# Sharing the layer-norm statistics of the prologue between the Vector and Scalar engines, with the first projections moved one block earlier

A Trainium2 kernel in raw Bass, reviewed for correctness before it was run.

## The reference

~~~python
import numpy as np
import jax
import jax.numpy as jnp
def _softmax(x, axis=-1):
    return jax.nn.softmax(x, axis=axis)
def _gelu(x):
    return jax.nn.gelu(x, approximate=True)
def _silu(x):
    return jax.nn.silu(x)
def _sigmoid(x):
    return jax.nn.sigmoid(x)
def _layernorm(x, axis=-1, eps=1e-05):
    m = jnp.mean(x, axis=axis, keepdims=True)
    v = jnp.var(x, axis=axis, keepdims=True)
    return (x - m) / jnp.sqrt(v + eps)
def _scatter_add(tgt, idx, src, axis=0):
    return tgt.at[idx].add(src)
def _segment_sum(src, seg, n):
    return jax.ops.segment_sum(src, seg, n)
kernel_name = 'mk_recurrent_d1_jaxref_r4_53a5fc'
def setup_inputs(seed: int=0):
    np.random.seed(seed)
    _w = jnp.asarray
    def _L0_attn_setup():
        import jax, jax.numpy as jnp
        import numpy as np
        B, S, HID = (2, 512, 512)
        H, D, K = (16, 128, 4)
        ROPE_BASE = 1000000.0
        EPS_NORM = 1e-06
        def _silu(u):
            return u * jax.nn.sigmoid(u)
        def _causal_dwconv(x_bsc, w_ck):
            C, Kw = w_ck.shape
            y = jax.lax.conv_general_dilated(x_bsc.transpose(0, 2, 1), w_ck[:, None, :], (1,), [(Kw - 1, 0)], dimension_numbers=('NCH', 'OIH', 'NCH'), feature_group_count=C)
            return y.transpose(0, 2, 1)
        def _lag(u, s):
            if s == 0:
                return u
            pad = [(0, 0), (s, 0)] + [(0, 0)] * (u.ndim - 2)
            return jnp.pad(u, pad)[:, :u.shape[1]]
        key = jax.random.key(seed)
        ks = jax.random.split(key, 12)
        p = lambda k, shape: jax.random.normal(k, shape, jnp.float32) * 0.02
        x = jax.random.normal(ks[0], (B, S, HID), jnp.float32)
        return {'x': x, 'Wq': p(ks[1], (HID, H * D)), 'Wk': p(ks[2], (HID, H * D)), 'Wv': p(ks[3], (HID, H * D)), 'Wz': p(ks[4], (HID, H * D)), 'Wa': p(ks[5], (HID, H)), 'Wb': p(ks[6], (HID, H)), 'conv_q_w': p(ks[7], (H * D, K)), 'conv_k_w': p(ks[8], (H * D, K)), 'conv_v_w': p(ks[9], (H * D, K)), 'norm_w': jnp.ones((H * D,), jnp.float32), 'Wout': p(ks[10], (H * D, HID))}
    _L0_attn_in = _L0_attn_setup()
    def _L0_ffn_setup():
        import jax, jax.numpy as jnp
        import numpy as np
        @jax.custom_vjp
        def ste_sign(x):
            return jnp.sign(x)
        def _ste_fwd(x):
            return (jnp.sign(x), None)
        def _ste_bwd(_, g):
            return (g,)
        ste_sign.defvjp(_ste_fwd, _ste_bwd)
        D_MODEL = 512
        D_HIDDEN = 2048
        key = jax.random.key(seed)
        k_x, k_up, k_dn = jax.random.split(key, 3)
        x = jax.random.normal(k_x, (2, 512, D_MODEL), dtype=jnp.float32)
        up_weight = jax.random.normal(k_up, (D_HIDDEN, D_MODEL), dtype=jnp.float32) * 0.02
        down_weight = jax.random.normal(k_dn, (D_MODEL, D_HIDDEN), dtype=jnp.float32) * 0.02
        up_scale = jnp.ones((D_HIDDEN,), dtype=jnp.float32)
        down_scale = jnp.ones((D_MODEL,), dtype=jnp.float32)
        output_scale = jnp.ones((1,), dtype=jnp.float32)
        return {'x': x, 'up_weight': up_weight, 'down_weight': down_weight, 'up_scale': up_scale, 'down_scale': down_scale, 'output_scale': output_scale}
    _L0_ffn_in = _L0_ffn_setup()
    _d = {'L0_attn_x': _L0_attn_in['x'], 'L0_attn_Wq': _L0_attn_in['Wq'], 'L0_attn_Wk': _L0_attn_in['Wk'], 'L0_attn_Wv': _L0_attn_in['Wv'], 'L0_attn_Wz': _L0_attn_in['Wz'], 'L0_attn_Wa': _L0_attn_in['Wa'], 'L0_attn_Wb': _L0_attn_in['Wb'], 'L0_attn_conv_q_w': _L0_attn_in['conv_q_w'], 'L0_attn_conv_k_w': _L0_attn_in['conv_k_w'], 'L0_attn_conv_v_w': _L0_attn_in['conv_v_w'], 'L0_attn_norm_w': _L0_attn_in['norm_w'], 'L0_attn_Wout': _L0_attn_in['Wout'], 'L0_ffn_up_weight': _L0_ffn_in['up_weight'], 'L0_ffn_down_weight': _L0_ffn_in['down_weight'], 'L0_ffn_up_scale': _L0_ffn_in['up_scale'], 'L0_ffn_down_scale': _L0_ffn_in['down_scale'], 'L0_ffn_output_scale': _L0_ffn_in['output_scale']}
    _x0 = _d['L0_attn_x']
    _d['L0_attn_x'] = jax.random.normal(jax.random.fold_in(jax.random.key(seed), 1), (1, 2048, 512), dtype=_x0.dtype)
    del _x0
    return _d
def reference(L0_attn_x, L0_attn_Wq, L0_attn_Wk, L0_attn_Wv, L0_attn_Wz, L0_attn_Wa, L0_attn_Wb, L0_attn_conv_q_w, L0_attn_conv_k_w, L0_attn_conv_v_w, L0_attn_norm_w, L0_attn_Wout, L0_ffn_up_weight, L0_ffn_down_weight, L0_ffn_up_scale, L0_ffn_down_scale, L0_ffn_output_scale):
    def _L0_attn_ref(x, Wq, Wk, Wv, Wz, Wa, Wb, conv_q_w, conv_k_w, conv_v_w, norm_w, Wout):
        import jax, jax.numpy as jnp
        import numpy as np
        B, S, HID = (2, 512, 512)
        H, D, K = (16, 128, 4)
        ROPE_BASE = 1000000.0
        EPS_NORM = 1e-06
        def _silu(u):
            return u * jax.nn.sigmoid(u)
        def _causal_dwconv(x_bsc, w_ck):
            C, Kw = w_ck.shape
            y = jax.lax.conv_general_dilated(x_bsc.transpose(0, 2, 1), w_ck[:, None, :], (1,), [(Kw - 1, 0)], dimension_numbers=('NCH', 'OIH', 'NCH'), feature_group_count=C)
            return y.transpose(0, 2, 1)
        def _lag(u, s):
            if s == 0:
                return u
            pad = [(0, 0), (s, 0)] + [(0, 0)] * (u.ndim - 2)
            return jnp.pad(u, pad)[:, :u.shape[1]]
        Bc, Sc, _ = x.shape
        q = _silu(x @ Wq)
        k = _silu(x @ Wk)
        v = _silu(x @ Wv)
        z = x @ Wz
        a = x @ Wa
        b = x @ Wb
        q = _causal_dwconv(q, conv_q_w)
        k = _causal_dwconv(k, conv_k_w)
        v = _causal_dwconv(v, conv_v_w)
        q = q.reshape(Bc, Sc, H, D)
        k = k.reshape(Bc, Sc, H, D)
        v = v.reshape(Bc, Sc, H, D)
        inv = 1.0 / ROPE_BASE ** (jnp.arange(0, D, 2, dtype=jnp.float32) / D)
        fr = jnp.arange(Sc, dtype=jnp.float32)[:, None] * inv[None, :]
        cos = jnp.concatenate([jnp.cos(fr), jnp.cos(fr)], -1)[None, :, None, :]
        sin = jnp.concatenate([jnp.sin(fr), jnp.sin(fr)], -1)[None, :, None, :]
        def rot_half(u):
            u1, u2 = jnp.split(u, 2, axis=-1)
            return jnp.concatenate([-u2, u1], axis=-1)
        q = q * cos + rot_half(q) * sin
        k = k * cos + rot_half(k) * sin
        q = q / jnp.maximum(jnp.linalg.norm(q, axis=-1, keepdims=True), 1e-12)
        k = k / jnp.maximum(jnp.linalg.norm(k, axis=-1, keepdims=True), 1e-12)
        scale = 1.0 / D ** 0.5
        out = jnp.zeros_like(v)
        for s in range(K):
            k_s = _lag(k, s)
            v_s = _lag(v, s)
            a_s = _lag(a, s)
            attn = jnp.einsum('bshd,bshd->bsh', q, k_s) * scale
            gate = jax.nn.sigmoid(a_s * b)
            out = out + (attn * gate)[..., None] * v_s
        out = out.reshape(Bc, Sc, H * D)
        rms = jax.lax.rsqrt(jnp.mean(out * out, axis=-1, keepdims=True) + EPS_NORM)
        out = out * rms * norm_w * _silu(z)
        return out @ Wout
    def _L0_ffn_ref(x, up_weight, down_weight, up_scale, down_scale, output_scale):
        import jax, jax.numpy as jnp
        import numpy as np
        @jax.custom_vjp
        def ste_sign(x):
            return jnp.sign(x)
        def _ste_fwd(x):
            return (jnp.sign(x), None)
        def _ste_bwd(_, g):
            return (g,)
        ste_sign.defvjp(_ste_fwd, _ste_bwd)
        D_MODEL = 512
        D_HIDDEN = 2048
        up_w = ste_sign(up_weight)
        down_w = ste_sign(down_weight)
        hidden = jnp.einsum('bsd,hd->bsh', x, up_w) * up_scale
        hidden = jax.nn.relu(hidden)
        out = jnp.einsum('bsh,dh->bsd', hidden, down_w) * down_scale
        return out * output_scale
    x = L0_attn_x
    xn = _layernorm(x, axis=-1)
    s = _L0_attn_ref(xn, L0_attn_Wq, L0_attn_Wk, L0_attn_Wv, L0_attn_Wz, L0_attn_Wa, L0_attn_Wb, L0_attn_conv_q_w, L0_attn_conv_k_w, L0_attn_conv_v_w, L0_attn_norm_w, L0_attn_Wout)
    g = _silu(_L0_ffn_ref(xn, L0_ffn_up_weight, L0_ffn_down_weight, L0_ffn_up_scale, L0_ffn_down_scale, L0_ffn_output_scale))
    x = x + s * g
    return x
_drawn_inputs = setup_inputs
def setup_inputs(seed=0):
    import zlib
    import numpy as np
    out = dict(_drawn_inputs(seed))
    spreads = {'L0_attn_norm_w': (1.0, 0.2),
     'L0_ffn_up_scale': (1.0, 0.2),
     'L0_ffn_down_scale': (1.0, 0.2)}
    factors = {}
    for name, (base, spread) in spreads.items():
        noise = np.random.default_rng([zlib.crc32(name.encode()), seed]).standard_normal(out[name].shape)
        drawn = base * np.exp(spread * noise) if base else spread * noise
        out[name] = jnp.asarray(drawn.astype(out[name].dtype))
    for name, factor in factors.items():
        out[name] = (out[name] * factor).astype(out[name].dtype)
    return out
~~~

## The kernel before

This version passed the check below.

Parts that the change does not touch are left out, as marked.

~~~python
import concourse.bass as bass
from concourse import mybir
from contextlib import ExitStack
def gated_recurrent_block_kernel(
    nc: bass.Bass,
    x: bass.AP,
    wq: bass.AP,
    wk: bass.AP,
    wv: bass.AP,
    wz: bass.AP,
    wa: bass.AP,
    wb: bass.AP,
    conv_q: bass.AP,
    conv_k: bass.AP,
    conv_v: bass.AP,
    norm_w: bass.AP,
    wout: bass.AP,
    up_t: bass.AP,
    down_t: bass.AP,
    up_scale: bass.AP,
    down_scale: bass.AP,
    output_scale: bass.AP,
# ... lines 23 to 26 left out
):
    fp32 = mybir.dt.float32
    f32r = mybir.dt.float32r
    ALU = mybir.AluOpType
    ACT = mybir.ActivationFunctionType
    P = 128
    S, HID = x.shape
    KT = HID // P
    HD = wq.shape[1]
    D = P
    H = HD // D
    FH = up_t.shape[1]
    FT = FH // P
    CH = 512
    G = S // CH
    BC = CH // P
    NB = S // P
    LAGS = 4
    HALO = LAGS - 1
    TAPS = 4
    BW = P + LAGS
    AB = 2 * H
    LN_EPS, RMS_EPS, NORM_FLOOR = 1e-5, 1e-6, 1e-24
    SCALE = float(D) ** -0.5
    C_ID, C_SEL, C_HALO, C_BAND, C_PER = 0, P, 2 * P, 3 * P, 3 * P + BW
    o_scratch = nc.dram_tensor("o_scratch", [HD, S], fp32).ap()
# ... lines 53 to 57 left out
    with top:
        def sb(name, shape, dt=fp32, at=top):
            return at.enter_context(nc.sbuf_tensor(name, shape, dt))
        def sem(name, at=top):
            return at.enter_context(nc.semaphore(name))
# ... lines 63 to 72 left out
        WG = 2
        up_raw = sb("up_raw", [P, 2, KT, WG * P])
        down_raw = sb("down_raw", [P, 2, WG, HID])
        up_in = [sem(f"up_in{i}") for i in range(2)]
        down_in = [sem(f"down_in{i}") for i in range(2)]
# ... lines 78 to 84 left out
        SQ_EARLY = 2 * BC
# ... lines 86 to 95 left out
        banks = [top.enter_context(nc.psum_tensor(f"bank{i}", [P, 512], fp32)) for i in range(4)]
        pair = top.enter_context(nc.psum_tensor("bank45", [P, 1024], fp32))
        banks2 = [top.enter_context(nc.psum_tensor(f"bank{i}", [P, 512], fp32)) for i in (6, 7)]
# ... lines 99 to 113 left out
def attention(nc, env):
    (fp32, f32r, ALU, ACT, P, S, HID, KT, H, D, CH, G, BC, NB, LAGS, HALO, TAPS, BW, AB, SCALE, LN_EPS,
     NORM_FLOOR, sb, sem, wait) = (
        env[n] for n in ("fp32", "f32r", "ALU", "ACT", "P", "S", "HID", "KT", "H", "D", "CH", "G", "BC", "NB",
                         "LAGS", "HALO", "TAPS", "BW", "AB", "SCALE", "LN_EPS", "NORM_FLOOR", "sb", "sem",
                         "wait"))
    (const, neg_half, x_hi, x_lo, sq_sum, ident, sel_own, sel_next, band, period, banks, pair, banks2, cw, gate0,
# ... lines 121 to 127 left out
    NC = H * G
    HALF = D // 2
    with ExitStack() as ctx:
# ... lines 131 to 140 left out
        sel_r = sb("sel_r", [P, 2, P], f32r, at=ctx)
        gate_k = sb("gate_k", [P, G, BC, LAGS], at=ctx)
        gates = sb("gates", [P, BC, LAGS], at=ctx)
        coef = sb("coef", [P, 2, BC, BW], at=ctx)
        v_tok = sb("v_tok", [P, NB, D], at=ctx)
        z_act = sb("z_act", [P, 2, CH], at=ctx)
        out_sq = sb("out_sq", [P, CH], at=ctx)
        o_buf = sb("o_buf", [P, 2, CH], at=ctx)
        bank_qv, bank_kz = banks[0], banks[1]
        bank_tqv, bank_tk = banks[2], banks[3]
        bank_out, bank_rq = banks2
        scores = pair[:, :].rearrange("p (b n) -> p b n", b=BC)[:, :, 0:BW]
        def flat(t, dims):
            return t if dims == 2 else t.rearrange("p a b -> p (a b)" if dims == 3 else "p a b c -> p (a b c)")
        homes = (flat(up_raw[:, :, :, :], 4), flat(down_raw[:, :, :, :], 4), flat(v_tok[:, :, :], 3),
                 rot["k"][:, :])
        xt = [home.rearrange("p (b d) -> p b d", b=BC) for home in homes]
        spare = flat(coef[:, :, :, :], 4)
        stats = spare[:, 0:6 * NB].rearrange("p (b n) -> p b n", b=NB)
        mean_var = spare[:, 6 * NB:8 * NB].rearrange("p (b n) -> p b n", b=NB)
        rstd = spare[:, 8 * NB:9 * NB]
        ab_raw, ab_hi, ab_lo = raw["z"], w_hi["z"], w_lo["z"]
        ab_t = rot["q"][0:AB, 0:S]
        ab = out_sq[:, :].rearrange("p (b n) -> p b n", b=NB)
        bx = flat(v_tok[:, :, :], 3)[:, 0:(NB + 1) * H * LAGS].rearrange(
            "p (b h r) -> p b h r", b=NB + 1, h=H)
        turn_banks = (banks[2][:, :], banks[3][:, :], pair[:, 0:CH], pair[:, CH:2 * CH])
        ab_banks = (banks2[0][:, :], banks2[1][:, :])
        bank_ab, pick_banks = pair[:, 0:CH], (pair[:, CH:2 * CH], banks2[0][:, :])
        HALF_NB = NB // 2
        const_in = sem("const_in", ctx)
        x_in = [sem(f"x_in{i}", ctx) for i in range(BC + G - 1)]
        small_in = sem("small_in", ctx)
        ab_zeroed = sem("ab_zeroed", ctx)
        root_set = sem("root_set", ctx)
        ab_in = sem("ab_in", ctx)
        stats_done = sem("stats_done", ctx)
        moments = sem("moments", ctx)
        var_eps = sem("var_eps", ctx)
        rstd_done = sem("rstd_done", ctx)
        normed = sem("normed", ctx)
        turned_x = sem("turned_x", ctx)
        hi_done = sem("hi_done", ctx)
        lo_done = sem("lo_done", ctx)
        abw_hi = sem("abw_hi", ctx)
        abw_lo = sem("abw_lo", ctx)
        ab_proj = sem("ab_proj", ctx)
        abt_done = sem("abt_done", ctx)
        ab_turned = sem("ab_turned", ctx)
        ab_done = sem("ab_done", ctx)
        bx_done = sem("bx_done", ctx)
        picked = sem("picked", ctx)
        prod_done = sem("prod_done", ctx)
        tanh_done = sem("tanh_done", ctx)
        gate_done = sem("gate_done", ctx)
        tables_in = sem("tables_in", ctx)
        cleared = sem("cleared", ctx)
        proj_done = {n: sem(f"proj_done_{n}", ctx) for n in "qkvz"}
        silu_done = {n: sem(f"silu_done_{n}", ctx) for n in "qkv"}
        tap_done = {n: sem(f"tap_done_{n}", ctx) for n in "qkv"}
# ... lines 201 to 225 left out
        def back(h, g, k):
            h2, g2 = (h, g - k) if g >= k else (h - 1, g - k + G)
            if isinstance(h2, int) and not 0 <= h2 < H:
                return None
            return h2, g2
        def schedule(eng, step):
# ... lines 232 to 248 left out
        def _(sp):
            def load_x(g):
                sp.dma_start(xt[g], x_view[:, g * BC:(g + 1) * BC, :]).then_inc(x_in[BC + g - 1], 16)
            x_view = env["x"].rearrange("(b p) d -> p b d", p=P)
            for b in range(BC):
                sp.dma_start(xt[0][:, b, :], x_view[:, b, :]).then_inc(x_in[b], 16)
                if b == 0:
                    sp.dma_start(const[:, :], env["masks"]).then_inc(const_in, 16)
# ... lines 257 to 277 left out
            def step(h, g):
                c = h * G + g
                if not is_last(h):
                    if g == 0:
                        for n in "qkv":
                            load_weights(n, h + 1)
                    if g == 2:
                        load_weights("z", h + 1)
                if not (isinstance(h, int) and h >= H):
                    for n in "qk":
                        wait(sp, conv_done[n], 3 * c + 3)
                        wait(sp, rope_done[n], 3 * (c - 1))
                        for to, frm in ((0, HALF), (HALF, 0)):
                            sp.dma_start(swapped[n][to:to + HALF, g % 2, :], y[n][frm:frm + HALF, g % 2, :]
                                         ).then_inc(swap_in[n][g % 2], 16)
                if at := back(h, g, 3):
                    h3, g3 = at
                    wait(sp, o_done, c - 2)
                    sp.dma_start(o_scratch[bass.ds(h3 * D, D), cols(g3)], o_buf[:, g3 % 2, :]
                                 ).then_inc(o_stored[g3 % 2], 16)
            for i in range(2):
                env["load_ffn_weights"](sp, i)
            schedule(sp, step)
        @block.gpsimd
        def _(pool):
            def root_of_variance(b):
                pool.wait_ge(moments, b + 1)
                nc.gpsimd.tensor_scalar(rstd[:, b:b + 1], mean_var[:, b, 1:2], LN_EPS, None, ALU.add
                                        ).then_inc(var_eps, 1)
                pool.wait_ge(var_eps, b + 1)
                nc.gpsimd.tensor_tensor(rstd[:, b:b + 1], rstd[:, b:b + 1], neg_half[:, b:b + 1], ALU.pow
                                        ).then_inc(rstd_done, 1)
            nc.gpsimd.memset(neg_half[:, :], -0.5).then_inc(root_set, 1)
            nc.gpsimd.memset(ab_raw[:, :, :], 0.0).then_inc(ab_zeroed, 1)
            pool.wait_ge(root_set, 1)
            for b in range(BC):
                root_of_variance(b)
            nc.gpsimd.memset(ones[:, :], 1.0).then_inc(ones_set, 1)
            for n in "qkv":
                nc.gpsimd.memset(u[n][:, 0, 0:HALO], 0.0).then_inc(cleared, 1)
            nc.gpsimd.memset(rot["q"][:, S:S + LAGS], 0.0).then_inc(cleared, 1)
            nc.gpsimd.memset(rq_parts[:, NB, :, :].bitcast(fp32), 0.0).then_inc(cleared, 1)
            nc.gpsimd.memset(sq_sum[:, :], 0.0).then_inc(cleared, 1)
            def split_lo(n, h):
                wait(pool, whi_done[n], h + 1)
                nc.gpsimd.tensor_tensor(w_lo[n][:, :, :], raw[n][:, :, :], w_hi[n][:, :, :].bitcast(fp32),
                                        ALU.subtract).then_inc(wlo_done[n], 1)
            for b in range(BC, NB):
                root_of_variance(b)
                if b == 2 * BC - 1:
                    pool.wait_ge(abw_hi, 1)
                    nc.gpsimd.tensor_tensor(ab_lo[:, :, :], ab_raw[:, :, :], ab_hi[:, :, :].bitcast(fp32),
                                            ALU.subtract).then_inc(abw_lo, 1)
                if b in (BC + 1, 2 * BC + 1, 3 * BC + 1):
                    split_lo("qkv"[b // BC - 1], 0)
            split_lo("z", 0)
            pool.wait_ge(const_in, 16)
            pool.wait_ge(gate_done, 2)
            def step(h, g):
                c = h * G + g
                if at := back(h, g, 1):
                    h1, g1 = at
                    blocks = slice(g1 * BC, (g1 + 1) * BC)
                    wait(pool, floor_done, c)
                    nc.gpsimd.tensor_tensor(rnorm[:, g1 % 2, :], norms[:, g1 % 2, :],
                                            neg_half[:, 0:2 * BC], ALU.pow).then_inc(root_done, 1)
                    wait(pool, root_done, c)
                    wait(pool, rq_done, c - 1)
                    spread = (rnorm[:, g1 % 2, 0:BC][:, :, None].broadcast_to([P, BC, LAGS]),
                              period[:, None, :].broadcast_to([P, BC, LAGS]))
                    nc.gpsimd.tensor_tensor(rq_x[:, :, :], *spread, ALU.mult).then_inc(rq_spread, 1)
                    wait(pool, rq_picked, c - 3)
                    nc.gpsimd.tensor_tensor(rq_parts[:, blocks, 0, :], *spread, ALU.mult).then_inc(rq_spread, 1)
                    wait(pool, rq_spread, 2 * c)
                    nc.gpsimd.tensor_tensor(rq_parts[:, blocks, 1, :], rq_x[:, :, :],
                                            rq_parts[:, blocks, 0, :].bitcast(fp32), ALU.subtract
                                            ).then_inc(rq_done, 1)
                    wait(pool, gates_done, c - 3)
                    nc.gpsimd.tensor_tensor(
                        gate_k[:, g1, :, :], gate0[:, blocks, bass.ds(h1 * LAGS, LAGS)],
                        rnorm[:, g1 % 2, BC:2 * BC][:, :, None].broadcast_to([P, BC, LAGS]),
                        ALU.mult).then_inc(rnorm_done, 1)
                if g == 1 and back(h, g, 0) and not (isinstance(h, int) and h == 0):
                    split_lo("z", h)
                if g == 3 and not is_last(h):
                    for n in "qkv":
                        split_lo(n, h + 1)
            schedule(pool, step)
        @block.scalar
        def _(act):
            def ab_out(g):
                act.wait_ge(ab_proj, g + 1)
                nc.scalar.activation(ab_t[:, g * CH:(g + 1) * CH], ab_banks[g % 2][0:AB, :], ACT.Copy
                                     ).then_inc(abt_done, 1)
            act.wait_ge(const_in, 16)
            nc.scalar.activation(sel_r[:, :, :].rearrange("p a n -> p (a n)"), const[:, P:3 * P], ACT.Copy
                                 ).then_inc(sel_done, 1)
            for b in range(NB):
                if b == BC:
                    act.wait_ge(ab_in, 32)
                    nc.scalar.activation(ab_hi[:, :, :], ab_raw[:, :, :], ACT.Copy).then_inc(abw_hi, 1)
                act.wait_ge(turned_x, b + 1)
                nc.scalar.activation(x_hi[:, :, b * P:(b + 1) * P],
                                     turn_banks[b % 4].rearrange("p (t n) -> p t n", t=KT),
                                     ACT.Copy).then_inc(hi_done, 1)
                if b % 3 == 2 and b // 3 < 3:
                    n = "qkv"[b // 3]
                    act.wait_ge(raw_in[n], 16)
                    nc.scalar.activation(w_hi[n][:, :, :], raw[n][:, :, :], ACT.Copy).then_inc(whi_done[n], 1)
                if b == 3 * BC:
                    ab_out(0)
            ab_out(1)
            act.wait_ge(small_in, 16 * 5)
            act.wait_ge(cleared, 6)
            def split_hi(n, h, c):
                wait(act, raw_in[n], 16 * (h + 1))
                wait(act, proj_done[n], c + 1)
                nc.scalar.activation(w_hi[n][:, :, :], raw[n][:, :, :], ACT.Copy).then_inc(whi_done[n], 1)
            def silu_and_tap(n, bank, h, g, c):
                wait(act, proj_done[n], c + 1)
                wait(act, conv_done[n], 3 * (c - 1))
                nc.scalar.activation(u[n][:, g % 2, HALO:], bank[:, :], ACT.Silu).then_inc(silu_done[n], 1)
                wait(act, conv_done[n], 3 * c)
                wait(act, silu_done[n], 2 * c + 1)
                if n == "v":
                    wait(act, turned_v, c - 1)
                else:
                    wait(act, rope_done[n], 3 * (c - 1))
                    wait(act, turned_qk, c - 1)
                if g < G - 1:
                    nc.scalar.activation(u[n][:, (g + 1) % 2, 0:HALO], bank[:, CH - HALO:CH], ACT.Silu
                                         ).then_inc(silu_done[n], 1)
                else:
                    nc.scalar.activation(u[n][:, 0, 0:HALO], rot["q"][:, S:S + HALO], ACT.Copy
                                         ).then_inc(silu_done[n], 1)
                nc.scalar.activation(y[n][:, g % 2, :], u[n][:, g % 2, 0:CH], ACT.Copy,
                                     scale=cw[n][:, bass.ds(h * TAPS, 1)]).then_inc(tap_done[n], 1)
            silu_and_tap("q", bank_qv, 0, 0, 0)
# ... lines 416 to 418 left out
            act.wait_ge(raw_in["z"], 16)
            nc.scalar.activation(w_hi["z"][:, :, :], raw["z"][:, :, :], ACT.Copy).then_inc(whi_done["z"], 1)
            def step(h, g):
                c = h * G + g
                front = back(h, g, 0)
                if at := back(h, g, 1):
# ... lines 425 to 427 left out
                    for i, bank in enumerate((bank_tqv, bank_tk)):
                        for b in range(BC):
                            block_of = bank[:, b * P:(b + 1) * P]
                            last = nc.scalar.activation(block_of, block_of, ACT.Square,
                                                        accum_out=norms[:, g1 % 2, i * BC + b:i * BC + b + 1])
                    last.then_inc(norms_done, 1)
                if front and not is_start(h, g):
                    silu_and_tap("q", bank_qv, h, g, c)
                    silu_and_tap("k", bank_kz, h, g, c)
                if at := back(h, g, 1):
# ... lines 438 to 440 left out
                    nc.scalar.activation(v_tok[:, g1 * BC:(g1 + 1) * BC, :],
                                         bank_tqv[:, :].rearrange("p (b d) -> p b d", b=BC),
                                         ACT.Copy).then_inc(v_tok_done, 1)
                if g == 3 and not is_last(h):
                    split_hi("q", h + 1, c)
                if front:
                    silu_and_tap("v", bank_qv, h, g, c)
                if g == 3 and not is_last(h):
                    split_hi("k", h + 1, c)
                    split_hi("v", h + 1, c)
                if back(h, g, 3):
                    wait(act, out_done, c - 2)
                    wait(act, sq_added, c - 3)
                    nc.scalar.activation(out_sq[:, :], bank_out[:, :], ACT.Square).then_inc(out_sq_done, 1)
                if is_start(h, g - 1):
                    for i in range(2):
                        part = gate0[:, i * HALF_NB:(i + 1) * HALF_NB, :]
                        act.wait_ge(prod_done, i + 1)
                        nc.scalar.activation(part, part, ACT.Tanh, scale=0.5).then_inc(tanh_done, 1)
                if at := back(h, g, 2):
                    g2 = at[1]
                    wait(act, proj_done["z"], c - 1)
                    wait(act, o_done, c - 3)
                    nc.scalar.activation(z_act[:, g2 % 2, :], bank_kz[:, :], ACT.Silu).then_inc(z_done, 1)
                if g == 1 and front and not (isinstance(h, int) and h == 0):
                    split_hi("z", h, c - 2)
            schedule(act, step)
        @block.vector
        def _(dve):
            def moments_of(b):
                if b < BC:
                    dve.wait_ge(x_in[b], 16)
                elif b % BC == 0:
                    dve.wait_ge(x_in[BC - 1 + b // BC], 16)
                nc.vector.bn_stats(stats[:, b, :], xt[b // BC][:, b % BC, :]).then_inc(stats_done, 1)
                dve.wait_ge(stats_done, b + 1)
                nc.vector.bn_aggr(mean_var[:, b, :], stats[:, b, :]).then_inc(moments, 1)
            def normalize(b):
                part = xt[b // BC][:, b % BC, :]
                dve.wait_ge(rstd_done, b + 1)
                nc.vector.tensor_scalar(part, part, mean_var[:, b, 0:1], rstd[:, b:b + 1],
                                        ALU.subtract, ALU.mult).then_inc(normed, 1)
            def x_low(b):
                dve.wait_ge(hi_done, b + 1)
                nc.vector.tensor_tensor(
                    x_lo[:, :, b * P:(b + 1) * P], turn_banks[b % 4].rearrange("p (t n) -> p t n", t=KT),
                    x_hi[:, :, b * P:(b + 1) * P].bitcast(fp32), ALU.subtract).then_inc(lo_done, 1)
            for b in range(NB + 4):
                if b < NB:
                    moments_of(b)
                if 2 <= b < NB + 2:
                    normalize(b - 2)
                if b >= 4:
                    x_low(b - 4)
            def conv_tap(n, i, h, g, c):
                if i == 1:
                    wait(dve, tap_done[n], c + 1)
                else:
                    wait(dve, conv_done[n], 3 * c + i - 1)
                nc.vector.scalar_tensor_tensor(
                    y[n][:, g % 2, :], u[n][:, g % 2, i:i + CH], cw[n][:, bass.ds(h * TAPS + i, 1)],
                    y[n][:, g % 2, :], ALU.mult, ALU.add).then_inc(conv_done[n], 1)
            def rope(n, i, g, c):
                to, sw = rot[n][:, cols(g)], swapped[n][:, g % 2, :]
                if i == 0:
                    wait(dve, conv_done[n], 3 * c + 3)
                    wait(dve, scores_done, c - 3)
                    op = nc.vector.tensor_tensor(to, y[n][:, g % 2, :], cos[:, cols(g)], ALU.mult)
                elif i == 1:
                    wait(dve, swap_in[n][g % 2], 32 * (c // 2 + 1) if isinstance(c, int) else
                         c * 16 + (32 if g % 2 == 0 else 16))
                    op = nc.vector.tensor_tensor(sw, sw, sin[:, cols(g)], ALU.mult)
                else:
                    wait(dve, rope_done[n], 3 * c + 2)
                    op = nc.vector.tensor_tensor(to, to, sw, ALU.add)
                op.then_inc(rope_done[n], 1)
            def step(h, g):
                c = h * G + g
                if at := back(h, g, 1):
                    g1 = at[1]
                    wait(dve, norms_done, c)
                    nc.vector.tensor_scalar(norms[:, g1 % 2, :], norms[:, g1 % 2, :], NORM_FLOOR, None, ALU.max
                                            ).then_inc(floor_done, 1)
                if back(h, g, 0):
# ... lines 525 to 527 left out
                if is_start(h, g):
# ... lines 529 to 533 left out
                    for r in range(LAGS):
                        nc.vector.tensor_scalar(bx[:, 0:NB, :, r], ab[:, :, H:AB], period[:, r:r + 1], None, ALU.mult
                                                ).then_inc(bx_done, 1)
                if is_start(h, g - 1):
                    for i in range(2):
                        blocks = slice(i * HALF_NB, (i + 1) * HALF_NB)
                        dve.wait_ge(picked, i + 1)
                        nc.vector.tensor_tensor(
                            gate0[:, blocks, :].rearrange("p b (h r) -> p b h r", h=H),
                            pick_banks[i].rearrange("p (b h r) -> p b h r", b=HALF_NB, h=H),
                            ab[:, blocks, 0:H][:, :, :, None].broadcast_to([P, HALF_NB, H, LAGS]),
                            ALU.mult).then_inc(prod_done, 1)
                if is_start(h, g):
                    dve.wait_ge(tables_in, 32)
# ... lines 548 to 556 left out
                if is_start(h, g - 1):
                    for i in range(2):
                        part = gate0[:, i * HALF_NB:(i + 1) * HALF_NB, :]
                        dve.wait_ge(tanh_done, i + 1)
                        nc.vector.tensor_scalar(part, part, 1.0, 0.5 * SCALE, ALU.add, ALU.mult
                                                ).then_inc(gate_done, 1)
                at2, at3 = back(h, g, 2), back(h, g, 3)
                if at2:
# ... lines 565 to 568 left out
                    nc.vector.tensor_reduce(gates[:, :, :], parts.rearrange("p b k r -> p b r k"),
                                            mybir.AxisListType.X, ALU.add).then_inc(rq_joined, 1)
                    wait(dve, rq_joined, c - 1)
                    wait(dve, rnorm_done, c - 1)
                    nc.vector.tensor_tensor(gates[:, :, :], gates[:, :, :], gate_k[:, g2, :, :], ALU.mult
                                            ).then_inc(gates_done, 1)
                    wait(dve, scores_done, c - 1)
                    wait(dve, out_done, c - 2)
                    wait(dve, gates_done, c - 1)
                    nc.vector.tensor_tensor(
                        w.rearrange("p b (a r) -> p b a r", r=LAGS),
                        scores.rearrange("p b (a r) -> p b a r", r=LAGS),
                        gates[:, :, None, :].broadcast_to([P, BC, BW // LAGS, LAGS]),
                        ALU.mult).then_inc(gated, 1)
                if at3:
                    h3, g3 = at3
                    wait(dve, out_sq_done, c - 2)
                    wait(dve, z_done, c - 2)
                    wait(dve, o_stored[g3 % 2], 16 * ((c - 3) // 2) if isinstance(c, int) else
                         8 * (c - 3) - (8 if g3 % 2 else 0))
                    nc.vector.scalar_tensor_tensor(o_buf[:, g3 % 2, :], bank_out[:, :],
                                                   nw_sb[:, bass.ds(h3, 1)], z_act[:, g3 % 2, :],
                                                   ALU.mult, ALU.mult).then_inc(o_done, 1)
                if at2:
                    wait(dve, gated, c - 1)
                    nc.vector.tensor_tensor(w, w, band[:, None, :].broadcast_to([P, BC, BW]), ALU.mult
                                            ).then_inc(coef_done, 1)
                if at3:
                    nc.vector.tensor_tensor(sq_sum[:, cols(g3)], sq_sum[:, cols(g3)], out_sq[:, :], ALU.add
                                            ).then_inc(sq_added, 1)
            schedule(dve, step)
        @block.tensor
        def _(pe):
            def turn_x(b):
                pe.wait_ge(normed, b + 1)
                wait(pe, lo_done, b - 3)
                for t in range(KT):
                    last = nc.tensor.transpose(turn_banks[b % 4][:, t * P:(t + 1) * P],
                                               xt[b // BC][:, b % BC, t * P:(t + 1) * P], ident)
                last.then_inc(turned_x, 1)
            TERMS = 3 * KT
            def project_ab(g, terms=range(TERMS)):
                if terms[0] == 0:
                    pe.wait_ge(abw_lo, 1)
                    pe.wait_ge(lo_done, (g + 1) * BC)
                    wait(pe, abt_done, g - 1)
                for i in terms:
                    w, part = ((ab_hi, x_hi), (ab_lo, x_hi), (ab_hi, x_lo))[i // KT]
                    last = nc.tensor.matmul(ab_banks[g % 2], w[:, i % KT, :], part[:, i % KT, cols(g)],
                                            start=(i == 0), stop=(i == TERMS - 1))
                if terms[-1] == TERMS - 1:
                    last.then_inc(ab_proj, 1)
            def project(n, bank, h, g, c, terms=range(TERMS)):
                if terms[0] == 0:
                    wait(pe, wlo_done[n], h + 1)
                for i in terms:
                    w, part = ((w_hi, x_hi), (w_lo, x_hi), (w_hi, x_lo))[i // KT]
                    last = nc.tensor.matmul(bank[:, :], w[n][:, i % KT, :], part[:, i % KT, cols(g)],
                                            start=(i == 0), stop=(i == TERMS - 1))
                if terms[-1] == TERMS - 1:
                    last.then_inc(proj_done[n], 1)
            pe.wait_ge(const_in, 16)
            for b in range(NB):
                turn_x(b)
                half = range(b % 2 * TERMS // 2, (b % 2 + 1) * TERMS // 2)
                if b // 2 == BC:
                    pe.wait_ge(lo_done, BC)
                    project("q", bank_qv, 0, 0, 0, half)
                elif b // 2 == BC + 1:
                    project_ab(0, half)
                elif b // 2 == BC + 2:
                    project("k", bank_kz, 0, 0, 0, half)
                elif b // 2 == BC + 3:
                    project_ab(1, half)
            project_ab(2)
            project_ab(3)
            pe.wait_ge(cleared, 6)
            def turn_v(g1, c):
                wait(pe, norms_done, c)
                wait(pe, conv_done["v"], 3 * c)
                for b in range(BC):
                    last = nc.tensor.transpose(bank_tqv[:, b * P:(b + 1) * P],
                                               y["v"][:, g1 % 2, b * P:(b + 1) * P], ident)
                last.then_inc(turned_v, 1)
            def sum_values(g3, c):
                wait(pe, coef_done, c - 2)
                wait(pe, v_tok_done, c - 2)
                wait(pe, o_done, c - 3)
                if g3 > 0:
                    nc.tensor.matmul(bank_out[:, 0:LAGS], v_tok[:, g3 * BC - 1, :],
                                     coef[:, (g3 - 1) % 2, BC - 1, P:BW], start=True, stop=False,
                                     skip_group_check=True)
                for b in range(BC):
                    width = BW if b < BC - 1 else P
                    last = nc.tensor.matmul(bank_out[:, b * P:b * P + width], v_tok[:, g3 * BC + b, :],
                                            coef[:, g3 % 2, b, 0:width], start=(b == 0 and g3 == 0),
                                            stop=(b == BC - 1), skip_group_check=True)
                last.then_inc(out_done, 1)
            def step(h, g):
# ... lines 668 to 670 left out
                if at1:
# ... lines 672 to 679 left out
                    last.then_inc(turned_qk, 1)
                if front and not is_start(h, g):
                    wait(pe, silu_done["v"], 2 * c)
                    project("q", bank_qv, h, g, c)
                if is_start(h, g - 1):
                    pe.wait_ge(bx_done, LAGS + 1)
                    for i in range(2):
# ... lines 687 to 690 left out
                        nc.tensor.matmul(pick_banks[i], sel_next, after, start=False, stop=True
                                         ).then_inc(picked, 1)
                if front and not is_start(h, g):
                    wait(pe, z_done, c - 2)
                    project("k", bank_kz, h, g, c)
# ... lines 696 to 708 left out
                if at2:
                    if front:
                        wait(pe, silu_done["k"], 2 * c + 2)
                    else:
                        wait(pe, z_done, c - 2)
                    project("z", bank_kz, at2[0], at2[1], c - 2)
                if at1 and not front:
                    turn_v(at1[1], c)
                if at3 and not front:
                    if not at2:
                        pe.wait_ge(ones_set, 1)
                        pe.wait_ge(sq_added, NC - BC + SQ_EARLY // BC)
                        sum_squares(bank_tk, range(SQ_EARLY))
                    sum_values(at3[1], c)
                if at2:
                    g2 = at2[1]
                    ahead = 1 if g2 < G - 1 else 0
                    wait(pe, rq_done, c - 1 + ahead)
                    wait(pe, gates_done, c - 2)
# ... lines 728 to 743 left out
def ffn_and_output(nc, env):
    (fp32, f32r, ALU, ACT, P, S, HID, KT, H, D, HD, FT, CH, G, BC, NB, RMS_EPS, sb, sem, wait) = (
        env[n] for n in ("fp32", "f32r", "ALU", "ACT", "P", "S", "HID", "KT", "H", "D", "HD", "FT", "CH", "G",
                         "BC", "NB", "RMS_EPS", "sb", "sem", "wait"))
# ... lines 748 to 752 left out
    g_scratch = nc.dram_tensor("g_scratch", [S, HID], fp32).ap().rearrange("(b p) d -> p b d", p=P)
    x_view = env["x"].rearrange("(b p) d -> p b d", p=P)
    out_view = env["out"].rearrange("(b p) d -> p b d", p=P)
    WR = 4
    with ExitStack() as ctx:
# ... lines 758 to 871 left out
        @block.gpsimd
        def _(pool):
            pool.wait_ge(mean_done, 1)
            nc.gpsimd.tensor_tensor(rms[:, :], mean_sq[:, :], neg_half[:, 0:NB], ALU.pow).then_inc(rms_done, 1)
        @block.scalar
        def _(act):
# ... lines 878 to 885 left out
            def wout_hi(a, t):
                nc.scalar.activation(wo_tile(x_hi, a, t), wo_raw[:, t, :], ACT.Copy).then_inc(wo_hi_done, 1)
            def hidden(n, j, wout=None):
                i = n * FT + j
                if wout is not None:
# ... lines 891 to 896 left out
                wait(act, down_done, i - 1)
                nc.scalar.activation(hid_hi[:, j % 2, :], relu[:, j % 2, :], ACT.Copy).then_inc(hid_hi_done, 1)
                if wout is not None:
                    wout_hi(n - 1, wout)
# ... lines 901 to 904 left out
            def out_chunk(n):
                for h in range(H):
# ... lines 907 to 913 left out
                    else:
                        wait(act, proj_used, n * H + h - 1)
                    nc.scalar.activation(o_hi[:, h % 2, :], o_raw[:, h % WR, :], ACT.Copy).then_inc(o_hi_done, 1)
                    if is_first(n) and 1 <= h <= BC:
                        silu_g(G - 1, [h - 1])
# ... lines 919 to 934 left out
        def _(dve):
# ... lines 936 to 953 left out
            def finish(n, b, sums, last=False):
# ... lines 955 to 962 left out
                nc.vector.scalar_tensor_tensor(
                    y_out[:, b, :], sums[b], rms[:, bass.ds(n * BC + b, 1)], g_res[:, b, :],
                    ALU.mult, ALU.mult).then_inc(acc_read, 1)
                wait(dve, acc_read, (G + n) * BC + b + 1)
                nc.vector.tensor_tensor(y_out[:, b, :], y_out[:, b, :], x_res[:, b, :], ALU.add
# ... lines 968 to 990 left out
            nc.vector.tensor_scalar(
                mean_sq[:, :], bank_sq[:, 0:2 * NB].rearrange("p (b r) -> p b r", r=2)[:, :, 0],
                1.0 / HD, RMS_EPS, ALU.mult, ALU.add).then_inc(mean_done, 1)
            dve.wait_ge(scaled, 1)
            for j in range(FT):
# ... lines 996 to 1092 left out
def kernel(**inputs):
# ... lines 1094 to 1119 left out
    for name, a in arrays.items():
        a = np.ascontiguousarray(a)
        feed[f"in_{name}"] = a
        args[name] = nc.dram_tensor(f"in_{name}", a.shape, mybir.dt.from_np(a.dtype), kind="ExternalInput").ap()
    args["out"] = nc.dram_tensor("out_y", (seq, hid), mybir.dt.float32, kind="ExternalOutput").ap()
# ... lines 1125 to 1128 left out
~~~

## The change

The prologue's layer-norm statistics were all computed on the Vector engine with `bn_stats` and `bn_aggr`. The change gives every second block from block 5 on to the Scalar engine. That engine sums x through `accum_out`, Pool turns the sum into minus the mean, and a `Square` activation with that value as bias sums the squared deviations. Pool and the Vector engine then finish the root and the normalisation as before, and the Tensor engine starts its first half-projections one block earlier to fill the time gained.

~~~diff
--- before.py
+++ after.py
@@ -158,8 +158,11 @@
         spare = flat(coef[:, :, :, :], 4)
         stats = spare[:, 0:6 * NB].rearrange("p (b n) -> p b n", b=NB)
         mean_var = spare[:, 6 * NB:8 * NB].rearrange("p (b n) -> p b n", b=NB)
         rstd = spare[:, 8 * NB:9 * NB]
+        AHEAD = BC + 1
+        by_act = [b for b in range(NB) if b >= AHEAD and (b - AHEAD) % 2 == 0]
+        unused = y["v"]
         ab_raw, ab_hi, ab_lo = raw["z"], w_hi["z"], w_lo["z"]
         ab_t = rot["q"][0:AB, 0:S]
         ab = out_sq[:, :].rearrange("p (b n) -> p b n", b=NB)
         bx = flat(v_tok[:, :, :], 3)[:, 0:(NB + 1) * H * LAGS].rearrange(
@@ -175,8 +178,11 @@
         root_set = sem("root_set", ctx)
         ab_in = sem("ab_in", ctx)
         stats_done = sem("stats_done", ctx)
         moments = sem("moments", ctx)
+        x_summed = sem("x_summed", ctx)
+        minus_mean = sem("minus_mean", ctx)
+        squares_summed = sem("squares_summed", ctx)
         var_eps = sem("var_eps", ctx)
         rstd_done = sem("rstd_done", ctx)
         normed = sem("normed", ctx)
         turned_x = sem("turned_x", ctx)
@@ -300,14 +306,24 @@
             schedule(sp, step)
         @block.gpsimd
         def _(pool):
             def root_of_variance(b):
-                pool.wait_ge(moments, b + 1)
-                nc.gpsimd.tensor_scalar(rstd[:, b:b + 1], mean_var[:, b, 1:2], LN_EPS, None, ALU.add
-                                        ).then_inc(var_eps, 1)
+                before = len([i for i in by_act if i < b])
+                if b in by_act:
+                    pool.wait_ge(squares_summed, before + 1)
+                    nc.gpsimd.tensor_scalar(rstd[:, b:b + 1], mean_var[:, b, 1:2], 1.0 / HID, LN_EPS,
+                                            ALU.mult, ALU.add).then_inc(var_eps, 1)
+                else:
+                    pool.wait_ge(moments, b + 1 - before)
+                    nc.gpsimd.tensor_scalar(rstd[:, b:b + 1], mean_var[:, b, 1:2], LN_EPS, None, ALU.add
+                                            ).then_inc(var_eps, 1)
                 pool.wait_ge(var_eps, b + 1)
                 nc.gpsimd.tensor_tensor(rstd[:, b:b + 1], rstd[:, b:b + 1], neg_half[:, b:b + 1], ALU.pow
                                         ).then_inc(rstd_done, 1)
+            def mean_from_sum(i):
+                mean = mean_var[:, by_act[i], 0:1]
+                pool.wait_ge(x_summed, i + 1)
+                nc.gpsimd.tensor_scalar(mean, mean, -1.0 / HID, None, ALU.mult).then_inc(minus_mean, 1)
             nc.gpsimd.memset(neg_half[:, :], -0.5).then_inc(root_set, 1)
             nc.gpsimd.memset(ab_raw[:, :, :], 0.0).then_inc(ab_zeroed, 1)
             pool.wait_ge(root_set, 1)
             for b in range(BC):
@@ -322,8 +338,10 @@
                 wait(pool, whi_done[n], h + 1)
                 nc.gpsimd.tensor_tensor(w_lo[n][:, :, :], raw[n][:, :, :], w_hi[n][:, :, :].bitcast(fp32),
                                         ALU.subtract).then_inc(wlo_done[n], 1)
             for b in range(BC, NB):
+                if b - BC < len(by_act) * 2 and b % 2 == 0:
+                    mean_from_sum((b - BC) // 2)
                 root_of_variance(b)
                 if b == 2 * BC - 1:
                     pool.wait_ge(abw_hi, 1)
                     nc.gpsimd.tensor_tensor(ab_lo[:, :, :], ab_raw[:, :, :], ab_hi[:, :, :].bitcast(fp32),
@@ -371,16 +389,36 @@
                                      ).then_inc(abt_done, 1)
             act.wait_ge(const_in, 16)
             nc.scalar.activation(sel_r[:, :, :].rearrange("p a n -> p (a n)"), const[:, P:3 * P], ACT.Copy
                                  ).then_inc(sel_done, 1)
+            def sum_x(i):
+                b = by_act[i]
+                if i > 0:
+                    act.wait_ge(x_summed, i)
+                act.wait_ge(x_in[BC - 1 + b // BC], 16)
+                nc.scalar.activation(unused[:, 0, :], xt[b // BC][:, b % BC, :], ACT.Copy,
+                                     accum_out=mean_var[:, b, 0:1]).then_inc(x_summed, 1)
+            def sum_squares_of_x(i):
+                b = by_act[i]
+                if i > 0:
+                    act.wait_ge(squares_summed, i)
+                act.wait_ge(minus_mean, i + 1)
+                nc.scalar.activation(unused[:, 1, :], xt[b // BC][:, b % BC, :], ACT.Square,
+                                     bias=mean_var[:, b, 0:1], accum_out=mean_var[:, b, 1:2]
+                                     ).then_inc(squares_summed, 1)
             for b in range(NB):
+                stats_next = b + AHEAD in by_act
+                if stats_next:
+                    sum_x(by_act.index(b + AHEAD))
                 if b == BC:
                     act.wait_ge(ab_in, 32)
                     nc.scalar.activation(ab_hi[:, :, :], ab_raw[:, :, :], ACT.Copy).then_inc(abw_hi, 1)
                 act.wait_ge(turned_x, b + 1)
                 nc.scalar.activation(x_hi[:, :, b * P:(b + 1) * P],
                                      turn_banks[b % 4].rearrange("p (t n) -> p t n", t=KT),
                                      ACT.Copy).then_inc(hi_done, 1)
+                if stats_next:
+                    sum_squares_of_x(by_act.index(b + AHEAD))
                 if b % 3 == 2 and b // 3 < 3:
                     n = "qkv"[b // 3]
                     act.wait_ge(raw_in[n], 16)
                     nc.scalar.activation(w_hi[n][:, :, :], raw[n][:, :, :], ACT.Copy).then_inc(whi_done[n], 1)
@@ -467,27 +505,29 @@
             schedule(act, step)
         @block.vector
         def _(dve):
             def moments_of(b):
+                i = b - len([a for a in by_act if a < b])
                 if b < BC:
                     dve.wait_ge(x_in[b], 16)
                 elif b % BC == 0:
                     dve.wait_ge(x_in[BC - 1 + b // BC], 16)
                 nc.vector.bn_stats(stats[:, b, :], xt[b // BC][:, b % BC, :]).then_inc(stats_done, 1)
-                dve.wait_ge(stats_done, b + 1)
+                dve.wait_ge(stats_done, i + 1)
                 nc.vector.bn_aggr(mean_var[:, b, :], stats[:, b, :]).then_inc(moments, 1)
             def normalize(b):
                 part = xt[b // BC][:, b % BC, :]
                 dve.wait_ge(rstd_done, b + 1)
                 nc.vector.tensor_scalar(part, part, mean_var[:, b, 0:1], rstd[:, b:b + 1],
-                                        ALU.subtract, ALU.mult).then_inc(normed, 1)
+                                        ALU.add if b in by_act else ALU.subtract, ALU.mult
+                                        ).then_inc(normed, 1)
             def x_low(b):
                 dve.wait_ge(hi_done, b + 1)
                 nc.vector.tensor_tensor(
                     x_lo[:, :, b * P:(b + 1) * P], turn_banks[b % 4].rearrange("p (t n) -> p t n", t=KT),
                     x_hi[:, :, b * P:(b + 1) * P].bitcast(fp32), ALU.subtract).then_inc(lo_done, 1)
             for b in range(NB + 4):
-                if b < NB:
+                if b < NB and b not in by_act:
                     moments_of(b)
                 if 2 <= b < NB + 2:
                     normalize(b - 2)
                 if b >= 4:
@@ -629,17 +669,18 @@
                     last.then_inc(proj_done[n], 1)
             pe.wait_ge(const_in, 16)
             for b in range(NB):
                 turn_x(b)
-                half = range(b % 2 * TERMS // 2, (b % 2 + 1) * TERMS // 2)
-                if b // 2 == BC:
+                half = range((b + 1) % 2 * TERMS // 2, ((b + 1) % 2 + 1) * TERMS // 2)
+                at = (b + 1) // 2
+                if at == BC:
                     pe.wait_ge(lo_done, BC)
                     project("q", bank_qv, 0, 0, 0, half)
-                elif b // 2 == BC + 1:
+                elif at == BC + 1:
                     project_ab(0, half)
-                elif b // 2 == BC + 2:
+                elif at == BC + 2:
                     project("k", bank_kz, 0, 0, 0, half)
-                elif b // 2 == BC + 3:
+                elif at == BC + 3:
                     project_ab(1, half)
             project_ab(2)
             project_ab(3)
             pe.wait_ge(cleared, 6)
~~~

## The check

The check is the build for the chip, then a run in the instruction-level simulator with its race detector on. The run must end, and the outputs must be finite and agree with the reference within bounds. The ways it can end:

A. it passes
B. a data race: two accesses to the same memory (SBUF, PSUM or DRAM) that nothing orders, a PSUM bank conflict among them
C. a semaphore race: a wait that different increments can meet, or an increment or clear that is not ordered with a wait and can change what the wait sees
D. deadlock or hang: instructions wait on each other for ever, whether the build finds the cycle, the simulator stops, or the run times out
E. NaN or inf turns up in an output or on the way
F. wrong values: finite, but they differ from the reference by more than the check allows
G. a read of memory that was never written or still holds another tile's data, or an access out of bounds
H. the build refuses the kernel: no space, an operand or instruction that the hardware rules do not allow, or a check of the builder such as low-precision accumulation
I. the chip stops the program with an error

## The review, before the run

With S=2048 and HID=512, BC=4, NB=16 and AHEAD=5, so `by_act` = [5, 7, 9, 11, 13, 15]. ACT handles block b+5 during its trips b = 0, 2, 4, 6, 8, 10.

**Least trusted place: the new ACT–Pool round trip, set against the existing `whi_done` wait.**

ACT, trip by trip:
- b=0: `sum_x(0)`, then `x_hi` block 0, then `sum_squares_of_x(0)`, which waits `minus_mean` ≥ 1.
- b=1: `x_hi` block 1.
- b=2: `sum_x(1)`, then `x_hi` block 2, then `sum_squares_of_x(1)`, which runs `act.wait_ge(minus_mean, i + 1)`, that is ≥ 2. Only after it comes the `b % 3 == 2` branch, which writes `w_hi["q"]` and raises `whi_done["q"]` to 1.

Pool, after roots 0 to 3 and the memsets:
- b=4: `mean_from_sum(0)` brings `minus_mean` to 1, then `root_of_variance(4)`.
- b=5: `root_of_variance(5)` needs `squares_summed` ≥ 1, which ACT trip 0 supplies. Since 5 is BC + 1, `split_lo("q", 0)` follows and runs `wait(pool, whi_done[n], h + 1)`, that is `whi_done["q"]` ≥ 1.
- b=6: `mean_from_sum(1)` would bring `minus_mean` to 2.

ACT at b=2 needs `minus_mean` = 2, which Pool issues only at b=6. Pool at b=5 needs `whi_done["q"]` = 1, which ACT issues only after that same wait. Both queues run in order, and no other visible line increments either semaphore in the prologue. This is a cycle.

The other engines then stop too:
- `hi_done` stays at 3, so DVE stops in `x_low(3)`, which needs 4.
- `normed` stays at 6, so PE stops in `turn_x(6)`.

The old version had no such cycle, because ACT's `w_hi["q"]` waited only for `turned_x` and the weight DMA.

The other crossings are in order:
- `split_lo("k")` at Pool b=9 needs ACT b=5. That needs `minus_mean` 3, given at Pool b=8.
- `split_lo("v")` at Pool b=13 needs ACT b=8. That needs `minus_mean` 5, given at Pool b=12.
- `abw_hi` at Pool b=7 comes from ACT b=4, before `sum_squares_of_x(2)`.

Only the q split meets the cycle.

**Checked and found safe**
- `moments` and `stats_done` now count only DVE's blocks. `b + 1 - before` and `i + 1` match that count.
- `var_eps`, `rstd_done` and `normed` still count every block in order.
- `x_in[BC - 1 + b // BC]` gives indices 4 to 6 of seven. DVE's own waits fall on blocks 4, 8 and 12, none of them in `by_act`.
- `mean_var[:, b, 0:1]` goes ACT, Pool, ACT bias, DVE, ordered by `x_summed`, `minus_mean`, then `squares_summed` and `rstd_done`.
- The in-place normalise of an ACT block follows both ACT reads, through `squares_summed` and `rstd_done`.
- The two halves of `unused` (`y["v"]`) are discard outputs. Repeated writes are ordered by the waits on `x_summed` and `squares_summed`, and the visible real use comes after the prologue.
- Numerics: the mean is negated, so `ALU.add` is right, and `1.0 / HID` with `LN_EPS` gives variance plus epsilon.
- PE halves: b=7 takes range(0, 6) and b=8 takes range(6, 12). The pairs 9/10, 11/12 and 13/14 follow in the same way.
- Nothing in the new operands looks illegal to build. `accum_out` with `Square` is already used in `step`, and Pool touches only SBUF here.

**Chances:** A 3%, B 1%, C 1%, D 92%, E 0.5%, F 1%, G 0.5%, H 1%, I 0%.

Forecast: D

## The result

The version deadlocked.

~~~text
DeadlockException: Deadlock detected!
simulate(): machine quiescent with 33 timeline(s) still parked — deadlock:
  core 0 I-1611: parked on SemWait { wait: SyncWait { sync_type: semaphore, id: 140, ant_name: Some("hi_done"), wait_mode: sem_ge_imm, wait_value: Some(4), wait_reg: None }, receive_overhead_ns: 7 }
  core 0 I-1613: parked on DeviceAcquire { device: Engine { engine: DVE, component: WAIT_STAGE }, role: OTHER, parts: DeviceParts { mask: 65535, mode: 0 } }
  core 0 I-1615: parked on DeviceAcquire { device: Engine { engine: DVE, component: WAIT_STAGE }, role: OTHER, parts: DeviceParts { mask: 65535, mode: 0 } }
  core 0 I-1617: parked on DeviceAcquire { device: Engine { engine: DVE, component: WAIT_STAGE }, role: OTHER, parts: DeviceParts { mask: 65535, mode: 0 } }
  core 0 I-1619: parked on DeviceAcquire { device: Engine { engine: DVE, component: WAIT_STAGE }, role: OTHER, parts: DeviceParts { mask: 65535, mode: 0 } }
  core 0 I-1621: parked on DeviceAcquire { device: Engine { engine: DVE, component: WAIT_STAGE }, role: OTHER, parts: DeviceParts { mask: 65535, mode: 0 } }
  core 0 I-1623: parked on DeviceAcquire { device: Engine { engine: DVE, component: WAIT_STAGE }, role: OTHER, parts: DeviceParts { mask: 65535, mode: 0 } }
  core 0 I-1624: parked on DeviceAcquire { device: Engine { engine: DVE, component: WAIT_STAGE }, role: OTHER, parts: DeviceParts { mask: 65535, mode: 0 } }
  core 0 I-1626: parked on DeviceAcquire { device: Engine { engine: DVE, component: WAIT_STAGE }, role: OTHER, parts: DeviceParts { mask: 65535, mode: 0 } }
  core 0 I-1634: parked on DeviceAcquire { device: Engine { engine: DVE, component: ISSUE_QUEUE }, role: OTHER, parts: DeviceParts { mask: 65535, mode: 0 } }
  core 0 I-2628: parked on SemWait { wait: SyncWait { sync_type: semaphore, id: 138, ant_name: Some("normed"), wait_mode: sem_ge_imm, wait_value: Some(7), wait_reg: None }, receive_overhead_ns: 12 }
  core 0 I-366: parked on SemWait { wait: SyncWait { sync_type: semaphore, id: 111, ant_name: Some("whi_done_q"), wait_mode: sem_ge_imm, wait_value: Some(1), wait_reg: None }, receive_overhead_ns: 35 }
  core 0 I-368: parked on DeviceAcquire { device: Engine { engine: Pool, component: WAIT_STAGE }, role: OTHER, parts: DeviceParts { mask: 65535, mode: 0 } }
  core 0 I-370: parked on DeviceAcquire { device: Engine { engine: Pool, component: WAIT_STAGE }, role: OTHER, parts: DeviceParts { mask: 65535, mode: 0 } }
  core 0 I-372: parked on DeviceAcquire { device: Engine { engine: Pool, component: WAIT
~~~

## The repair

A later version passed the same check. Against the failing version:

~~~diff
--- before.py
+++ after.py
@@ -321,32 +321,34 @@
                                         ).then_inc(rstd_done, 1)
             def mean_from_sum(i):
                 mean = mean_var[:, by_act[i], 0:1]
                 pool.wait_ge(x_summed, i + 1)
                 nc.gpsimd.tensor_scalar(mean, mean, -1.0 / HID, None, ALU.mult).then_inc(minus_mean, 1)
             nc.gpsimd.memset(neg_half[:, :], -0.5).then_inc(root_set, 1)
             nc.gpsimd.memset(ab_raw[:, :, :], 0.0).then_inc(ab_zeroed, 1)
             pool.wait_ge(root_set, 1)
             for b in range(BC):
+                if b == BC - 1:
+                    mean_from_sum(0)
                 root_of_variance(b)
             nc.gpsimd.memset(ones[:, :], 1.0).then_inc(ones_set, 1)
             for n in "qkv":
                 nc.gpsimd.memset(u[n][:, 0, 0:HALO], 0.0).then_inc(cleared, 1)
             nc.gpsimd.memset(rot["q"][:, S:S + LAGS], 0.0).then_inc(cleared, 1)
             nc.gpsimd.memset(rq_parts[:, NB, :, :].bitcast(fp32), 0.0).then_inc(cleared, 1)
             nc.gpsimd.memset(sq_sum[:, :], 0.0).then_inc(cleared, 1)
             def split_lo(n, h):
                 wait(pool, whi_done[n], h + 1)
                 nc.gpsimd.tensor_tensor(w_lo[n][:, :, :], raw[n][:, :, :], w_hi[n][:, :, :].bitcast(fp32),
                                         ALU.subtract).then_inc(wlo_done[n], 1)
             for b in range(BC, NB):
-                if b - BC < len(by_act) * 2 and b % 2 == 0:
-                    mean_from_sum((b - BC) // 2)
+                if b + 2 in by_act and b > BC:
+                    mean_from_sum(by_act.index(b + 2))
                 root_of_variance(b)
                 if b == 2 * BC - 1:
                     pool.wait_ge(abw_hi, 1)
                     nc.gpsimd.tensor_tensor(ab_lo[:, :, :], ab_raw[:, :, :], ab_hi[:, :, :].bitcast(fp32),
                                             ALU.subtract).then_inc(abw_lo, 1)
                 if b in (BC + 1, 2 * BC + 1, 3 * BC + 1):
                     split_lo("qkv"[b // BC - 1], 0)
             split_lo("z", 0)
             pool.wait_ge(const_in, 16)
~~~

## Which parts matter

Each of these was run through the same check:

- only the part of the repair at lines 330 to 330 (from `root_of_variance(b)`) of the failing version: failed with a data race ("RaceCondition: Single-core race (core 0) / WRITE(coef) without proper synchronization with prior op READ(coef) which is Activation instruction #4, but this WRITE is only synchronized with Activation instructions through #2. / Prior Instruction I-690 : ACT Activation wait:S[minus_mean]>=1 out=[dt.float32@y_v_set+512:[[1024, 128], [1, 512]], dt.float32@coef_set+107:[[1056, 128], [1, 1]]] in=[dt.float32@down_raw_set+512:[[2048, 128], [1, 512]], dt.float32@coef_set+106:[[1056, 128], [1, 1]], 1, 0] func=ActivationFunctionType.Square  update:S[squares_summed]+")
- only the part of the repair at lines 342 to 343 (from `if b - BC < len(by_act) * 2 and b % 2 == 0:`) of the failing version: deadlocked, as before

## Why

With S = 2048 and HID = 512, BC = 4, NB = 16 and AHEAD = 5, so `by_act` is [5, 7, 9, 11, 13, 15]. The fault is where Pool publishes minus the mean: `if b - BC < len(by_act) * 2 and b % 2 == 0:` followed by `mean_from_sum((b - BC) // 2)`. Index 0 runs at Pool b = 4 and index 1 at b = 6. Between them, at b = BC + 1 = 5, Pool runs `split_lo("q", 0)`.

**Code order on Pool**
- b = 4: `mean_from_sum(0)` raises `minus_mean` to 1, then `root_of_variance(4)`.
- b = 5: `root_of_variance(5)`, then `split_lo("q", 0)`, which waits for `whi_done["q"]` ≥ 1.
- b = 6: `mean_from_sum(1)` would raise `minus_mean` to 2.

**Code order on ACT, trip b = 2**
- `sum_x(1)`, then the `x_hi` copy of block 2, which raises `hi_done` to 3.
- `sum_squares_of_x(1)`, which waits for `minus_mean` ≥ 2.
- The `b % 3 == 2` branch, which writes `w_hi["q"]` and raises `whi_done["q"]`.

ACT's wait for `minus_mean` 2 stands before its increment of `whi_done["q"]`. Pool's wait for that increment stands before its increment of `minus_mean` to 2. Each queue is in order, so neither engine moves.

The message fits. Pool is parked on `whi_done_q` ≥ 1. DVE is parked on `hi_done` ≥ 4, which is `x_low(3)`: ACT's trips 0 to 2 gave three increments. DVE had by then normalised block 5, so `normed` is 6, and PE waits for 7 in `turn_x(6)`. The printed list is cut off, and ACT's own wait is not in it.

**The repair.** The new condition `if b + 2 in by_act and b > BC:` runs indices 1 to 5 at Pool b = 5, 7, 9, 11 and 13. Index 1 now stands before `split_lo("q", 0)` in the same trip, so ACT can pass its wait and then write `w_hi["q"]`. This breaks the cycle itself and does not merely quiet the check. Index 0 would fall at b = 3, outside that loop, so `if b == BC - 1:` with `mean_from_sum(0)` was added to the first loop.

**The parts run alone** show that the two belong together.
- Only the added call: index 0 then runs at b = 3 and again at b = 4. The second run rewrites the mean of block 5 after waiting only for `x_summed` ≥ 1. Block 5's mean is at element 96 + 10 = 106 of `coef`, the `coef_set+106` that the named Square reads. Counted out, the `sel_r` copy, `sum_x(0)`, the `x_hi` copy and the Square are ACT's first four activations. That matches a write ordered through #2 only and a read at #4.
- Only the new condition: index 0 never runs. ACT waits in trip 0 for `minus_mean` ≥ 1, which stands before `sum_x(1)`. Pool at b = 5 waits in `mean_from_sum(1)` for `x_summed` ≥ 2, which stands before any increment of `minus_mean`. By the code this is a different cycle; its parked waits are not shown.

Moving index 0 to b = 3 is not what breaks the first cycle: the failing run got past ACT's trip 0 with index 0 at b = 4. Keeping it at b = 4 together with the new schedule for the rest would read as enough; not run. The test `b > BC` excludes nothing, because b = 4 already fails `b + 2 in by_act`. The changes to `moments`, `stats_done`, the normalise operation and the PE halves have no part in the fault, and the repair leaves them alone.

## On a chip

The cycle would hang a chip as well: it follows from the order of the waits in the code, and the Trainium skill's page "TensorE: Matmul & The Clock Gate" gives ScalarE and GpSimd as strict FIFO. The page "Debugging Trainium Hangs" names an unsatisfiable set of semaphore waits as a cause of hangs; by that page an execute that outlives its timeout comes back as `NRT_TIMEOUT` or as status 1204. No run on a chip is shown.

## The review in hindsight

The review was right in letter and cause. The deciding step was to write both in-order queues out trip by trip and to include waits the change did not touch: "ACT at b=2 needs `minus_mean` = 2, which Pool issues only at b=6. Pool at b=5 needs `whi_done["q"]` = 1, which ACT issues only after that same wait."

It then carried the stop to the other engines, giving `hi_done` at 3 with `x_low(3)` needing 4, and `normed` at 6 with PE in `turn_x(6)`. The tool printed exactly those waits, 4 and 7, along with Pool on `whi_done_q` ≥ 1.

It also tested the k and v splits and the `abw_hi` crossing, and found that only the q split closes a cycle. The repair leaves all three splits and the `abw_hi` wait where they were. No real flaw shows.

## What to carry to other kernels

When work is moved to another engine and adds a round trip of semaphores, list both engines' in-order queues trip by trip with the old waits in them, and look for a new wait placed ahead of an increment the other engine needs first. Check each index of the handshake by number, since one pair out of step is enough. When a producer call is moved to another trip, count that every index still runs exactly once: here one run too many gave a race, and one too few gave a deadlock.
